# A change to a kernel

A Trainium2 kernel in raw Bass. Each change is traced through the code before it is run; then its result is given, and at the end why.

## The inputs

From the reference program:

~~~python
kernel_name = 'mk_seq_postln_d1_jaxref_r8_20e676'
_drawn_inputs = setup_inputs
def setup_inputs(seed: int=0):
    np.random.seed(seed)
    _w = jnp.asarray
    def _L0_attn_setup():
        import jax, jax.numpy as jnp
        import numpy as np
        N_HEAD = 32
        ROPE_BASE = 10000.0
        def _rope_cos_sin(T, n_elem, dtype):
            theta = 1.0 / ROPE_BASE ** (jnp.arange(0, n_elem, 2, dtype=dtype) / n_elem)
            seq_idx = jnp.arange(T, dtype=dtype)
            idx_theta = jnp.outer(seq_idx, theta)
            idx_theta2 = jnp.concatenate([idx_theta, idx_theta], axis=-1)
            return (jnp.cos(idx_theta2), jnp.sin(idx_theta2))
        def _apply_rope(x, cos, sin):
            d2 = x.shape[-1] // 2
            rot = jnp.concatenate([-x[..., d2:], x[..., :d2]], axis=-1)
            return x * cos + rot * sin
        key = jax.random.key(seed)
        k1, k2, k3, k4 = jax.random.split(key, 4)
        B, T, C = (1, 256, 512)
        s_in = 1.0 / np.sqrt(C)
        return {'x': jax.random.normal(k1, (B, T, C), jnp.float32), 'w_attn': jax.random.normal(k2, (3 * C, C), jnp.float32) * s_in, 'w_proj': jax.random.normal(k3, (C, C), jnp.float32) * s_in, 'adapter_wte': jax.random.normal(k4, (10, C), jnp.float32), 'gating': jnp.ones((1,), jnp.float32)}
    _L0_attn_in = _L0_attn_setup()
    def _L0_ffn_setup():
        import jax, jax.numpy as jnp
        import numpy as np
        TOP_K = 2
        SCALING = 32.0 / 64.0
        key = jax.random.key(seed)
        ks = jax.random.split(key, 6)
        Bsz, S, Din, Dout, R, E = (4, 256, 512, 512, 64, 16)
        x = jax.random.normal(ks[0], (Bsz, S, Din), dtype=jnp.float32)
        base_w = jax.random.normal(ks[1], (Dout, Din), dtype=jnp.float32) * 0.02
        base_b = jax.random.normal(ks[2], (Dout,), dtype=jnp.float32) * 0.02
        A = jax.random.normal(ks[3], (R, Din), dtype=jnp.float32) * (1.0 / np.sqrt(Din))
        B = jax.random.normal(ks[4], (E, Dout, R), dtype=jnp.float32) * 0.02
        router_w = jax.random.normal(ks[5], (E, Din), dtype=jnp.float32) * 0.02
        return {'x': x, 'base_w': base_w, 'base_b': base_b, 'A': A, 'B': B, 'router_w': router_w}
    _L0_ffn_in = _L0_ffn_setup()
    _d = {'L0_attn_x': _L0_attn_in['x'], 'L0_attn_w_attn': _L0_attn_in['w_attn'], 'L0_attn_w_proj': _L0_attn_in['w_proj'], 'L0_attn_adapter_wte': _L0_attn_in['adapter_wte'], 'L0_attn_gating': _L0_attn_in['gating'], 'L0_ffn_base_w': _L0_ffn_in['base_w'], 'L0_ffn_base_b': _L0_ffn_in['base_b'], 'L0_ffn_A': _L0_ffn_in['A'], 'L0_ffn_B': _L0_ffn_in['B'], 'L0_ffn_router_w': _L0_ffn_in['router_w']}
    _x0 = _d['L0_attn_x']
    _d['L0_attn_x'] = jax.random.normal(jax.random.fold_in(jax.random.key(seed), 1), (2, 1024, 512), dtype=_x0.dtype)
    del _x0
    return _d
def setup_inputs(seed=0):
    import zlib
    import numpy as np
    out = dict(_drawn_inputs(seed))
    spreads = {}
    factors = {'L0_ffn_base_b': 3.179}
    for name, (base, spread) in spreads.items():
        noise = np.random.default_rng([zlib.crc32(name.encode()), seed]).standard_normal(out[name].shape)
        drawn = base * np.exp(spread * noise) if base else spread * noise
        out[name] = jnp.asarray(drawn.astype(out[name].dtype))
    for name, factor in factors.items():
        out[name] = (out[name] * factor).astype(out[name].dtype)
    return out
~~~

## The kernel

This version passes the check below. Parts that the changes do not touch are left out, as marked.

~~~python
from contextlib import ExitStack
import concourse.bass as bass
from concourse import mybir
F32 = mybir.dt.float32
F32R = mybir.dt.float32r
I32 = mybir.dt.int32
ALU = mybir.AluOpType
ACT = mybir.ActivationFunctionType
AX = mybir.AxisListType
NB, T, C, H = 2, 1024, 512, 32
# ... lines 11 to 16 stand in the diff
NTT = T // TT
BANK = 512
HG = 4
GB = H // HG
G = NB * GB
QT = T // P
# ... lines 23 to 71 left out
NS = len(TILE_STEPS)
SCORE_BANKS = HG * NS
SCORE_BUFS, MAX_BUFS, PT_BUFS = 3, 4, 6
# ... lines 75 to 157 left out
NTC = NB * QT
# ... lines 159 to 167 left out
X_AT, ROUTER_AT = 25, (31, 33)
HIGH_X_AT, ROUTER_EXP_AT = 26, 35
# ... lines 170 to 176 stand in the diff
WEIGHTS_AT = {7: [(0, 0)], 8: [(0, 1)], 10: [(0, 2)], 11: [(1, 0)], 12: [(0, 3), (1, 1)], 13: [(1, 2)], 14: [(1, 3)]}
def runs(pick):
# ... lines 179 to 202 left out
def build(nc, d):
    with ExitStack() as ctx:
        def sem(name):
            return ctx.enter_context(nc.semaphore(name))
        def psum(name, cols, dt=F32):
            return ctx.enter_context(nc.psum_tensor(name, [P, cols], dt))
        def sb(stack, name, shape, dt=F32):
            return stack.enter_context(nc.sbuf_tensor(name, shape, dt))
# ... lines 211 to 221 left out
            v_all = sb(v, "v_all", [P, G, QT, HG * HD])
        b_low = sb(ctx, "b_low", [P, 4, CC, C], F32R)
        y_all = sb(ctx, "y_all", [P, CC, NB * T])
        with ExitStack() as a:
# ... lines 226 to 245 left out
            with ExitStack() as a0:
# ... lines 247 to 249 left out
            with ExitStack() as a1:
                asb = [sb(a1, f"asb{i}", [P, H, J]) for i in range(2)]
                pa = [sb(a1, f"pa{i}", [P, H, J]) for i in range(4)]
        bc = ctx.enter_context(ExitStack())
        with ExitStack() as e:
# ... lines 255 to 271 stand in the diff
        yts = sb(bc, "yts", [P, T])
        yv = sb(bc, "yv", [P, T])
        rspread = sb(bc, "rspread", [P, T])
        den = sb(bc, "den", [P, T // 32])
        rden = sb(bc, "rden", [P, T // 32])
        nq = sb(bc, "nq", [P, 2, P], F32R)
        def rows_of(buf, i, dt=F32R):
            dims = "p a t" if len(buf.shape) == 3 else "p a b c"
            flat = buf[:].rearrange(f"{dims} -> p ({dims[2:]})")
            return (flat if flat.dtype == dt else flat.bitcast(dt))[:, i * C:(i + 1) * C]
        yth, ytl = ([rows_of(qs[2], 2 * n + i).rearrange("p (c n) -> p c n", c=CC) for i in range(2)] for n in range(2))
        gth_end, gtl_end = (qs[2][:, i].rearrange("p (c n) -> p c n", c=8) for i in range(2))
        def x_parts(t, m):
# ... lines 285 to 292 stand in the diff
            return (gth_end, gtl_end) if isinstance(t, int) and t == NTC - 2 else (gth[:], gtl[:])
# ... lines 294 to 301 stand in the diff
            xth = [sb(c, f"xth{i}", [P, CC, P], F32R) for i in range(2)]
            xtl = [sb(c, f"xtl{i}", [P, CC, P], F32R) for i in range(2)]
            wbh1 = sb(c, "wbh1", [P, CC, C], F32R)
            gth, gtl = (sb(c, name, [P, 8, P], F32R) for name in ("gth", "gtl"))
            bias = sb(c, "bias", [P, C])
            gbuf = [sb(c, f"g{i}", [P, E, R]) for i in range(2)]
            outb = [sb(c, f"outb{i}", [P, C]) for i in range(2)]
# ... lines 309 to 314 stand in the diff
            return half(6 + use % 2) if use < EARLY[1] else half(SCORE_BUFS + use % MAX_BUFS)
        values_out = half(SCORE_BUFS + MAX_BUFS)
        def score_out(g, c):
            return half(LAST_BANKS[c % len(LAST_BANKS)] if g == G - 1 else (g * SCORE_BANKS + c) % SCORE_BUFS)
# ... lines 319 to 322 left out
        def ahead(value):
            return not isinstance(value, int) or value > 0
        def apart(eng, value):
            if not isinstance(value, int):
                eng.sem_inc(S("carrier"), 1)
        def S(name):
            if name not in s:
                s[name] = sem(name)
            return s[name]
        def three(pe, out, lh, ll, rh, rl, first, last):
            pe.matmul(out, lh, rh, start=first, stop=False)
            pe.matmul(out, ll, rh, start=False, stop=False)
            return pe.matmul(out, lh, rl, start=False, stop=last)
# ... lines 336 to 339 left out
        wT_d = d["w_attnT"].rearrange("(c p) n -> p c n", p=P)
        y_flat = y_all[:].rearrange("p c t -> p (c t)")
# ... lines 342 to 348 stand in the diff
        W_K, W_V = CC, CC + 1
        def x_quarter(c_):
            return (xs, x_raw)[c_ // 2][:, c_ % 2]
        W_PARTS = [tuple((wv if n0 == 2 * C else wq)[:, cs_, n0 % (2 * C):n0 % (2 * C) + C] for wq, wv in ((wqh, wvh), (wql, wvl)))
# ... lines 353 to 355 left out
        def issue_group(eng, g, slot, done, picks=(0, 1)):
            for pick in picks:
                dst, src = ((qs[slot], q_parts), (ks[slot], k_parts))[pick]
# ... lines 359 to 365 left out
        def _(sp):
            sp.nop().then_inc(S("pst0"), HEAD["pst0"])
            sp.nop().then_inc(S("pst1"), HEAD["pst1"])
            def load_w(i):
                cs_, n0 = W_PIECES[i]
                sp.dma_start(w_raw[:, cs_, n0:n0 + C], wT_d[:, cs_, n0:n0 + C]).then_inc(S(f"w{i}_ld"), 16)
            for c_ in range(CC):
                sp.dma_start(x_quarter(c_), xT_d[:, c_, 0:TT]).then_inc(S(f"x{c_}_ld" if c_ else "x_ld"), 16)
# ... lines 374 to 383 left out
            sp.dma_start(cmask[:, BANK - P:], d["cmask"]).then_inc(S("mask_ld"), 16)
# ... lines 385 to 396 left out
            def load_group(g, picks=(0, 1)):
                if g >= 3:
                    sp.wait_ge(S("score_full"), SCORE_BANKS * (g - 2))
# ... lines 400 to 443 left out
            def load_weight(n, c_):
                name, k0 = CW[n]
                sp.dma_start(wst[n][:, c_], d[name].rearrange("(c p) n -> p c n", p=P)[:, k0 + c_]).then_inc(S(f"cw{n}_{c_}_ld"), 16)
            def move_den(g, i):
                q0 = i * BANK
                sp.wait_ge(S("y_copied"), 2 * g + i + 1)
                if g > 0:
                    sp.wait_ge(S("den_inverted"), g)
                sp.dma_start(den[HALF * i:HALF * (i + 1)], yts[HD:P:VW, q0:q0 + BANK]).then_inc(S(f"den{i}_moved"), 16)
            def move_y(g, i):
                r0, q0 = HALF * (g % 2), i * BANK
                sp.wait_ge(S("y_copied"), 2 * g + i + 1)
# ... lines 456 to 470 left out
            def sp_group(g):
                if g == G - 1:
                    sp.wait_ge(S("max_read"), reads_before(MAX_TOTAL))
                    sp.dma_start(ar_raw, d["arT"].rearrange("(c p) n -> p c n", p=P)).then_inc(S("ar_ld"), 16)
# ... lines 475 to 501 left out
            def load_xin(t, m):
                if ahead(t - 1):
                    sp.wait_ge(S("x1_built"), t - 1)
                sp.dma_start(xin[m], x_d[bass.ds(t * P, P), :]).then_inc(S(f"xin{m}"), 16)
            def store_out(t, m):
                sp.wait_ge(S("out_built"), t + 1)
# ... lines 508 to 511 left out
            sp.dma_start(bias[:], d["base_b"].partition_broadcast(P)).then_inc(S("bias_ld"), 16)
# ... lines 513 to 523 left out
            for m in range(2):
                sp.wait_ge(S(f"ost{m}"), 16 * NTC // 2)
        @block.gpsimd
        def _(gp):
# ... lines 528 to 530 left out
            def remainder(tau, j):
                gp.wait_ge(S("part_high"), 4 * tau + j + 1)
                gp.tensor_tensor(part[j % 2][:, 1], rope[j % 2][:], part[j % 2][:, 0], ALU.subtract).then_inc(S("part_low"), 1)
            def divide(k, i):
# ... lines 535 to 544 left out
                gp.tensor_tensor(ydst, ydst, yv[:, q0:q0 + BANK], ALU.add).then_inc(S("y_added"), 1)
# ... lines 546 to 560 left out
            def split_y(t, m):
                if isinstance(t, int) and t == 0:
                    gp.wait_ge(S("y_added"), HEAD["y_added"] + 2 * CC)
                    gp.wait_ge(S("score_full"), (G - 2) * SCORE_BANKS)
# ... lines 565 to 571 left out
                gp.tensor_tensor(ytl[m], src, yth[m], ALU.subtract).then_inc(S("y_low"), 1)
# ... lines 573 to 586 left out
            def split_proj(c_):
                gp.wait_ge(S(f"cw0_{c_}_ld"), 16)
                gp.tensor_copy(wph[:, c_], wst[0][:, c_]).then_inc(S("wp_high"), 1)
                gp.wait_ge(S("wp_high"), c_ + 1)
                gp.tensor_tensor(wpl[:, c_], wst[0][:, c_], wph[:, c_], ALU.subtract).then_inc(S("wp_low"), 1)
            def mask_diagonal(g, i):
                hf, kbs = VALUE_STEPS[i]
                chunks = chunks_of(i)
                buf = pt[(NS * g + tile_of(i)) % PT_BUFS][:, chunks[0]:chunks[-1] + 1]
                gp.wait_ge(S("exp_done"), g * SCORE_BANKS + last_chunk(i) + 1)
# ... lines 597 to 622 left out
                    divide(g // 2 - 1, 0)
                    divide(g // 2 - 1, 1)
            for g in range(G):
# ... lines 626 to 637 stand in the diff
                if ahead(t - 1):
                    gp.wait_ge(S("g_transposed"), t - 1)
                gp.tensor_tensor(gbuf[m][:], comb[m][:].unsqueeze(2).to_broadcast([P, E, R]),
                                 hr[m][:].unsqueeze(1).to_broadcast([P, E, R]), ALU.mult).then_inc(S("g_built"), 1)
# ... lines 642 to 654 stand in the diff
            act.nop().then_inc(S("value_read"), HEAD["value_read"])
            act.nop().then_inc(S("x_high"), HEAD["x_high"])
            def w_high(i):
                cs_, n0 = W_PIECES[i]
                act.wait_ge(S(f"w{i}_ld"), 16)
                act.copy(W_PARTS[i][0], w_raw[:, cs_, n0:n0 + C]).then_inc(S("w_high"), 1)
            def x_high(tau, m, hf):
# ... lines 662 to 665 left out
                act.copy(xh[m][:, 2 * hf:2 * hf + 2], xs[:]).then_inc(S("x_high"), 1)
            def x_high_first(c_):
                act.wait_ge(S(f"x{c_}_ld" if c_ else "x_ld"), 16)
                act.copy(xh[0][:, c_], x_quarter(c_)).then_inc(S("x_high" if c_ % 2 else "x_high_even"), 1)
            def first(tau, j):
# ... lines 671 to 673 left out
                act.copy(part[j % 2][:, 0], rope[j % 2][:]).then_inc(S("part_high"), 1)
            def evac(tau, w, out, src):
                act.wait_ge(S("value_full"), NV * tau + w + 1)
                act.copy(out, src).then_inc(S("value_read"), 1)
            def exp_a(tau, a_):
                m = 4 * tau + a_
                act.wait_ge(S("adapter_shifted"), HEAD["adapter_shifted"] + m + 1)
                act.activation(asb[a_ % 2][:], asb[a_ % 2][:], ACT.Exp, scale=float(C) ** -0.5).then_inc(S("adapter_exp"), 1)
# ... lines 682 to 743 left out
            def evac_y(g, i):
# ... lines 745 to 748 left out
                act.copy(yts[:, i * BANK:(i + 1) * BANK], values_out).then_inc(S("y_copied"), 1)
            def hi_x(t, m):
                act.wait_ge(S("x1_transposed"), t + 1)
                if isinstance(t, int) and t == 0:
                    act.wait_ge(S("pv_done"), (G - 1) * NPV + READ_UP[LAST_OF_PT[0]])
                act.copy(x_parts(t, m)[0].rearrange("p c n -> p (c n)"), x_bank(t)).then_inc(S("x1_high"), 1)
            def hi_g(t):
                act.wait_ge(S("g_transposed"), t + 1)
                if isinstance(t, int) and t == NTC - 2:
                    act.wait_ge(S("proj_full"), NTC)
                for c0, nc_ in g_halves(t):
                    act.copy(expanded(t)[0][:, c0:c0 + nc_].rearrange("p c n -> p (c n)"),
# ... lines 761 to 768 stand in the diff
                if i == 0:
                    act.wait_ge(S("v_built"), g + 1)
# ... lines 771 to 774 left out
            def act_group(g):
                for c in range(SCORE_BANKS):
                    st, h = divmod(c, HG)
                    n, k = g * SCORE_BANKS + c, NS * g + st
# ... lines 779 to 783 left out
                    if c == COPY_AT[1] - SCORE_BANKS and g > 0:
# ... lines 785 to 795 left out
                    act.activation(pt[k % PT_BUFS][:, h], score_out(g, c), ACT.Exp,
                                   scale=float(HD) ** -0.5).then_inc(S("exp_done"), 1)
# ... lines 798 to 801 left out
            def act_c(j, m):
                sure = not isinstance(j, int)
# ... lines 804 to 815 left out
        def _(ve):
            ve.memset(cmask[:, 0:BANK - P], 0.0).then_inc(S("mask_cleared"), 1)
# ... lines 818 to 821 left out
            def w_low(i):
                cs_, n0 = W_PIECES[i]
                ve.wait_ge(S("w_high"), i + 1)
                ve.tensor_tensor(W_PARTS[i][1], w_raw[:, cs_, n0:n0 + C], W_PARTS[i][0], ALU.subtract).then_inc(S("w_low"), 1)
            def x_low(tau, m, hf):
                ve.wait_ge(S("x_high"), HEAD["x_high"] + 2 * tau + hf + 1)
                ve.tensor_tensor(xl[m][:, 2 * hf:2 * hf + 2], xs[:],
                                 xh[m][:, 2 * hf:2 * hf + 2], ALU.subtract).then_inc(S("x_low"), 1)
# ... lines 830 to 841 left out
            ve.tensor_tensor(atl[:].rearrange("p c (h j) -> p c h j", j=J),
                             at_raw[:].unsqueeze(2).to_broadcast([P, CC, 8, J]),
                             ath[:].rearrange("p c (h j) -> p c h j", j=J), ALU.subtract).then_inc(S("adapter_low"), 1)
# ... lines 845 to 847 left out
            def spread_adapter():
                ve.wait_ge(S("adapter_k_full"), 1)
                ve.tensor_copy(pat[0][:].rearrange("p a n -> p (a n)"), half(6)[0:80]).then_inc(S("adapter_k_copied"), 1)
# ... lines 851 to 863 left out
            def rotate(tau, u, j):
                n = 4 * tau + j
                ve.wait_ge(S("unit_full"), HEAD["unit_full"] + n + 1)
                if n < 8:
                    ve.wait_ge(S(f"cs{u}_ld"), 16)
# ... lines 869 to 881 left out
                ve.tensor_tensor(ro[:, 1], ro[:, 1], rtmp[1][:], ALU.add).then_inc(S("roped"), 1)
            def soft_shift(tau, a_):
# ... lines 884 to 889 left out
                ve.tensor_tensor(asb[a_ % 2][:], sc, asum[:, 0].unsqueeze(2).to_broadcast([P, H, J]),
                                 ALU.subtract).then_inc(S("adapter_shifted"), 1)
            def soft_scale(tau, a_):
                m, n = 4 * tau + a_, SOFT_TILE * tau + soft_before(a_, 1)
                ve.wait_ge(S("adapter_exp"), m + 1)
                ve.tensor_reduce(asum[:, 1], asb[a_ % 2][:], AX.X, ALU.add).then_inc(S("adapter_step"), 1)
# ... lines 896 to 923 left out
            def max_rows(g, use):
# ... lines 925 to 933 left out
                ve.scalar_tensor_tensor(out=mneg[:, :, 1], in0=rows, scalar=-1.0, in1=mneg[:, :, 0],
                                        op0=ALU.mult, op1=ALU.subtract).then_inc(S("max_negated"), 1)
# ... lines 936 to 997 left out
            for w in range(LEAD):
                max_bank(1, w, NMX + 1 + w)
# ... lines 1000 to 1005 stand in the diff
                    ve.wait_ge(S(f"cw{n}_{c_}_ld"), 16)
                    ve.tensor_copy(high, raw).then_inc(S("cweight_high"), 1)
                    ve.wait_ge(S("cweight_high"), CC * (n - 1) + c_ + 1)
                    ve.tensor_tensor(low, raw, high, ALU.subtract).then_inc(S("cweight_low"), 1)
            def lo_x(t, m):
                ve.wait_ge(S("x1_high"), t + 1)
                high, low = (part_.rearrange("p c n -> p (c n)") for part_ in x_parts(t, m))
                ve.tensor_tensor(low, x_bank(t), high, ALU.subtract).then_inc(S("x1_low"), 1)
            def lo_g(t):
                for i, (c0, nc_) in enumerate(g_halves(t)):
                    ve.wait_ge(S("g_high"), t + 1 + i)
                    high, low = (part_[:, c0:c0 + nc_].rearrange("p c n -> p (c n)") for part_ in expanded(t))
                    ve.tensor_tensor(low, bank[0][:, c0 * P:(c0 + nc_) * P], high, ALU.subtract).then_inc(S("g_low"), 1)
            def add_residual(t, m):
                ve.wait_ge(S("proj_full"), t + 1)
                ve.wait_ge(S(f"xin{m}"), 16 * ((t >> 1) + 1) if not isinstance(t, int) else 16 * (t // 2 + 1))
                ve.tensor_tensor(xin[m], xin[m], half(PROJ_BANK), ALU.add).then_inc(S("attn_summed"), 1)
            def add_ff(t, m):
                ve.wait_ge(S("ff_full"), t + 1)
                ve.wait_ge(S("x1_biased"), t + 1)
                ve.tensor_tensor(xb[m], xb[m], half(FF_BANK[m]), ALU.add).then_inc(S("ff_summed"), 1)
            def add_and_measure(j, m):
                sure = not isinstance(j, int)
                if sure or j < NTC:
                    add_residual(j, m)
                    ve.wait_ge(S("attn_summed"), j + 1)
                    ve.bn_stats(sm[:, 16:22], xin[m]).then_inc(S("x_measured"), 1)
            def measure_out(t, m):
                ve.wait_ge(S("ff_summed"), t + 1)
                apart(ve, t)
                ve.bn_stats(sm[:, 22:28], xb[m]).then_inc(S("out_measured"), 1)
            def finish(j, m, norm=True, choose=True):
                sure = not isinstance(j, int)
# ... lines 1039 to 1042 left out
                top, big, e_ = sm[:, 48:56], sm[:, 56:64], ex[1 - m][:, 0:E]
                def normed(n):
                    ve.wait_ge(S("norm_step"), k + n)
                def routed(n):
                    ve.wait_ge(S("route_step"), r + n)
                def iterate(n, part_):
# ... lines 1049 to 1053 left out
                    else:
                        ins = ve.scalar_tensor_tensor(out=y, in0=u, scalar=1.5, in1=y, op0=ALU.add, op1=ALU.mult)
                    ins.then_inc(S("norm_step"), 1)
                if norm:
                    if has_x:
                        ve.wait_ge(S("x_measured"), j + 1)
                        apart(ve, j)
                        ve.bn_aggr(sm[:, 28:30], sm[:, 16:22]).then_inc(S("x_aggregated"), 1)
                    if has_out:
                        ve.wait_ge(S("out_measured"), j - 2)
                        apart(ve, j)
                        ve.bn_aggr(sm[:, 30:32], sm[:, 22:28]).then_inc(S("out_aggregated"), 1)
                        ve.wait_ge(S("out_aggregated"), j - 2)
                    if has_x:
                        ve.wait_ge(S("x_aggregated"), j + 1)
                    var = sm[:, 28:32].rearrange("p (c s) -> p c s", s=2)[:, c0:c1, 1:2].rearrange("p c s -> p (c s)")
                    ve.tensor_scalar(v, var, EPS, None, ALU.add).then_inc(S("norm_step"), 1)
# ... lines 1071 to 1077 stand in the diff
                                     ).then_inc(S("norm_step"), 1)
                if choose:
                    routed(1)
                    ve.tensor_scalar(sm[:, 8 + o:9 + o], top[:, 0:1], -1.0, None, ALU.mult).then_inc(S("router_neg_max"), 1)
# ... lines 1082 to 1085 left out
                if choose:
                    ve.wait_ge(S("router_exp"), t + 1)
                    apart(ve, t + 1)
                    ve.max(big, ex[1 - m][:, 0:E + PADS]).then_inc(S("route_step"), 1)
                if norm:
                    iterate(1, 1)
                if choose:
                    routed(2)
                    ve.tensor_tensor(sm[:, 66:67], big[:, PADS:PADS + 1], big[:, PADS + 1:PADS + 2], ALU.add
                                     ).then_inc(S("route_step"), 1)
                    ve.match_replace(rest[:, 0:E + PADS], big, ex[1 - m][:, 0:E + PADS], 0.0).then_inc(S("route_step"), 1)
                if norm:
                    iterate(1, 2)
                if choose:
                    routed(3)
                    ve.scalar_tensor_tensor(out=sm[:, 67:68], in0=sm[:, 9 + o:10 + o], scalar=1e-6, in1=sm[:, 66:67],
                                            op0=ALU.mult, op1=ALU.add).then_inc(S("route_step"), 1)
                    routed(4)
                    ve.tensor_tensor(chosen[:], e_, rest[:, 0:E], ALU.subtract).then_inc(S("route_step"), 1)
                if norm:
                    iterate(2, 0)
                if choose:
                    routed(5)
                    ve.reciprocal(sm[:, 68:69], sm[:, 67:68]).then_inc(S("route_step"), 1)
                if norm:
                    iterate(2, 1)
                if choose:
                    routed(7)
                    if ahead(t - 1):
                        ve.wait_ge(S("g_built"), t - 1)
                    ve.tensor_scalar(comb[1 - m][:], chosen[:], sm[:, 68:69], 0.5, ALU.mult, ALU.mult).then_inc(S("combine"), 1)
                if norm:
# ... lines 1118 to 1125 stand in the diff
                    if sure or j >= 5:
                        ve.wait_ge(S(f"ost{1 - m}"), 16 * ((j - 3) >> 1))
                    ve.tensor_scalar(outb[1 - m][:], xb[1 - m], sm[:, 30:31], sm[:, 35:36], ALU.subtract, ALU.mult
                                     ).then_inc(S("out_built"), 1)
            def last_norm(m):
                t = NTC - 1
                k = [NORM_STEPS * (NTC + 2)]
# ... lines 1133 to 1136 left out
                v, y, u, h = (sm[:, n:n + 1] for n in (33, 35, 37, 38))
                ve.wait_ge(S("out_measured"), t + 1)
                ve.bn_aggr(sm[:, 30:32], sm[:, 22:28]).then_inc(S("out_aggregated"), 1)
                ve.wait_ge(S("out_aggregated"), t + 1)
                link(ve.tensor_scalar(v, sm[:, 31:32], EPS, None, ALU.add))
                link(ve.tensor_scalar(y.bitcast(I32), v.bitcast(I32), -0.5, float(0x5F3759DF), ALU.mult, ALU.add))
                link(ve.tensor_scalar(h, v, -0.5, None, ALU.mult))
                for _ in range(NEWTON):
                    link(ve.scalar_tensor_tensor(out=u, in0=y, scalar=h, in1=y, op0=ALU.mult, op1=ALU.mult))
                    link(ve.scalar_tensor_tensor(out=y, in0=u, scalar=1.5, in1=y, op0=ALU.add, op1=ALU.mult))
# ... lines 1147 to 1162 stand in the diff
            add_and_measure(1, 1)
            finish(1, 1, choose=False)
            finish(1, 1, norm=False)
            ve.wait_ge(S("pv_done"), G * NPV)
            lo_x(1, 1)
            split(3, range(0, CC - 1))
            finish(2, 0, norm=False)
# ... lines 1170 to 1175 stand in the diff
                sure = not isinstance(j, int)
                if not sure and j == NTC:
                    lo_x(j - 1, 1 - m)
                if not sure and j == NTC + 1:
                    lo_g(j - 2)
                if sure or j >= 3:
                    add_ff(j - 3, 1 - m)
                    measure_out(j - 3, 1 - m)
                if sure or 3 <= j < NTC:
                    lo_x(j - 1, 1 - m)
                if sure or 3 <= j <= NTC:
                    lo_g(j - 2)
                if sure or j >= 3:
                    add_and_measure(j, m)
                if not sure and j == NTC:
                    finish(j, m, norm=False)
# ... lines 1192 to 1197 stand in the diff
            last_norm((NTC - 1) % 2)
        @block.tensor
        def _(pe):
            pe.nop().then_inc(S("unit_full"), HEAD["unit_full"])
            pe.wait_ge(S("mask_cleared"), 1)
            for _ in range(WARM_UP):
                pe.matmul(half(7)[:, 0:BANK - P], cmask[:, 0:P], cmask[:, 0:BANK - P], start=True, stop=True)
            def adapter():
                pe.wait_ge(S("adapter_low"), 1)
                for i, (piece, bk) in enumerate(((W_K, 6), (W_V, 7))):
                    pe.wait_ge(S("w_low"), piece + 1)
                    high, low = W_PARTS[piece]
                    for c_ in range(CC):
                        last = three(pe, half(bk)[0:80], ath[:, c_], atl[:, c_], high[:, c_], low[:, c_], c_ == 0, c_ == CC - 1)
# ... lines 1212 to 1301 left out
            def score(g, c):
# ... lines 1303 to 1312 left out
                elif g == G - 1:
                    pe.wait_ge(S("exp_done"), n + 1 - len(LAST_BANKS))
                elif n >= SCORE_BUFS:
                    pe.wait_ge(S("exp_done"), n + 1 - SCORE_BUFS)
# ... lines 1317 to 1421 left out
            def weighted(g, i):
# ... lines 1423 to 1425 left out
                if i == 0 and g > 0:
                    pe.wait_ge(S("y_copied"), 2 * g)
                if i == LAST_VALUE[0] + 1:
                    pe.wait_ge(S("y_copied"), 2 * g + 1)
                if i in MASKED:
                    pe.wait_ge(S("diag_masked"), len(MASKED) * g + MASKED.index(i) + 1)
                else:
                    pe.wait_ge(S("exp_done"), g * SCORE_BANKS + last_chunk(i) + 1)
# ... lines 1434 to 1482 left out
            def proj(t, m, parts=range(CC)):
                if 0 in parts:
                    pe.wait_ge(S("y_low"), t + 1)
                    if ahead(t):
                        pe.wait_ge(S("attn_summed"), t)
                    if isinstance(t, int) and t == 2:
                        pe.wait_ge(S("router_exp"), 1)
                    pe.wait_ge(S("wp_low"), CC)
                for c_ in parts:
                    last = three(pe, half(PROJ_BANK), yth[m][:, c_], ytl[m][:, c_], wph[:, c_], wpl[:, c_], c_ == 0, c_ == CC - 1)
                if CC - 1 in parts:
                    last.then_inc(S("proj_full"), 1)
            def t_x(t, m):
                pe.wait_ge(S("x1_built"), t + 1)
                if ahead(t):
                    pe.wait_ge(S("x1_low"), t)
# ... lines 1499 to 1527 stand in the diff
            for g in range(G - 1):
                pe_group(g)
            pe_last()
            for i in range(NPV):
                if i == NPV - 1:
                    t_x(1, 1)
                if values_at(G - 1)[i] >= SCORE_BANKS:
                    weighted(G - 1, i)
            proj(2, 0)
            def t_g(t, m):
                pe.wait_ge(S("g_built"), t + 1)
                if ahead(t):
                    pe.wait_ge(S("g_low"), t)
                else:
                    pe.wait_ge(S("exp_done"), G * SCORE_BANKS)
                gf = gbuf[m][:].rearrange("p e r -> p (e r)")
# ... lines 1544 to 1562 stand in the diff
                    if isinstance(t, int) and t == NTC - 3 and c_ == LAST_TURNED:
                        t_x(t + 2, m)
                        t_g(t + 1, 1 - m)
                    if isinstance(t, int) and t == NTC - 2 and c_ == LAST_EXPANDED:
                        t_g(t + 1, 1 - m)
# ... lines 1568 to 1590 stand in the diff
def constants():
    import numpy as np
    theta = np.float32(1.0) / np.power(np.float32(10000.0), (np.arange(0, HD, 2, dtype=np.float32) / np.float32(HD)))
# ... lines 1594 to 1632 left out
~~~

## The check

Each version is built for the chip and then run in the instruction-level simulator with its race detector on. The run must end, and the outputs must be finite and agree with the reference within bounds. A version can fail by a data race, a semaphore race, a deadlock, NaN or inf, wrong values, a read of memory that it has not written, or a refusal by the build. The simulator fills memory that was never written with NaN and refuses most reads of bytes that still belong to an earlier tile.

## Change 1, to the kernel above

~~~diff
--- before.py
+++ after.py
@@ -11,6 +11,7 @@
 HD = C // H
 J = 10
 E, R = 16, 64
+AR = R + E
 P = 128
 CC = C // P
 TT = 512
@@ -170,7 +171,8 @@
 SPLIT_Y_AT = [20, 28]
 SPLIT_GROUPS = [8, 9, 11, 13]
 SPLIT_AT = 28
-PROJ_BANK, X_BANK, ROUTER_BANK, FF_BANK = 4, 5, 2, (7, 6)
+PROJ_BANK, X_BANK, BASE_PAIR, FF_BANK = 4, 5, 1, (7, 6)
+LEFT = (AR + C) // 2
 LAST_EXPANDED, LAST_TURNED = 5, 6
 WARM_UP = 6
 CW = [("w_projT", 0), ("base_wT", 0), ("B_T", 0), ("B_T", CC)]
@@ -255,17 +257,19 @@
             first_excess = sb(e, "first_excess", [P, HG, BANK])
         wph = sb(bc, "wph", [P, CC, C], F32R)
         wpl = sb(bc, "wpl", [P, CC, C], F32R)
-        arh = sb(bc, "arh", [P, CC, R + E], F32R)
         hr = [sb(bc, f"hr{i}", [P, R]) for i in range(2)]
         ex = [sb(bc, f"ex{i}", [P, E + 8]) for i in range(2)]
         sm = sb(bc, "sm", [P, 72])
         rest = sb(bc, "rest", [P, E + 8])
         chosen = sb(bc, "chosen", [P, E])
         comb = [sb(bc, f"comb{i}", [P, E]) for i in range(2)]
-        arl = sb(bc, "arl", [P, CC, R + E], F32R)
-        sb(bc, "spare", [P, 704 - 2 * R - 6 * E - 24 - 72 - CC * (R + E)])
+        sb(bc, "spare", [P, 2 * CC * AR + 704 - 2 * R - 6 * E - 24 - 72 - CC * (R + E)])
         qs, ks = [None] * 3, [None] * 3
         for i in range(3):
+            if i == 1:
+                with ExitStack() as e:
+                    wf_high = sb(e, "wf_high", [P, CC, AR + C], F32R)
+                    wf_low = sb(e, "wf_low", [P, CC, LEFT], F32R)
             qs[i] = sb(bc, f"qs{i}", [P, 2, T], F32R)
             ks[i] = sb(bc, f"ks{i}", [P, 2, T], F32R)
         vb = [sb(bc, f"vb{i}", [P, QT, HG, VW]) for i in range(2)]
@@ -285,8 +289,8 @@
             return xth[m][:], xtl[m][:]
         def x_bank(t):
             return half(FF_BANK[1] if isinstance(t, int) and t == 0 else X_BANK)
-        def router_bank(t):
-            return half(PROJ_BANK if isinstance(t, int) and t == 0 else ROUTER_BANK)
+        def router_of(t):
+            return half(PROJ_BANK)[:, 0:AR] if isinstance(t, int) and t == 0 else base_left[:, 0:AR]
         def g_halves(t):
             return [(0, CC), (CC, CC)] if isinstance(t, int) and t == NTC - 1 else [(0, 2 * CC)]
         def expanded(t):
@@ -294,8 +298,7 @@
         xin = [rows_of(vb[0], i, F32) for i in range(2)]
         ar_raw = cmask[:, 0:CC * (R + E)].rearrange("p (c n) -> p c n", c=CC)
         x1, xb = ([v_all[:].rearrange("p g q n -> p (g q n)")[:, (2 * n + i) * C:(2 * n + i + 1) * C] for i in range(2)] for n in range(2))
-        wfh, wfl, wbh0 = (buf[:].rearrange("p r t -> p (r t)").rearrange("p (c n) -> p c n", c=CC)
-                          for buf in (qs[1], ks[1], ks[2]))
+        wbh0 = ks[2][:].rearrange("p r t -> p (r t)").rearrange("p (c n) -> p c n", c=CC)
         with ExitStack() as b:
             pt = [sb(b, f"pt{i}", [P, HG, BANK]) for i in range(PT_BUFS)]
         with ExitStack() as c:
@@ -309,6 +312,8 @@
         bank = [psum(f"bank{i}", 2 * 512) for i in range(4)]
         def half(i, dt=None):
             return bank[i // 2][:, 512 * (i % 2):512 * (i % 2) + 512]
+        base_left, base_right = bank[BASE_PAIR][:, BANK - LEFT:BANK], bank[BASE_PAIR][:, BANK:BANK + AR + C - LEFT]
+        base_out = bank[BASE_PAIR][:, BANK - LEFT + AR:BANK - LEFT + AR + C]
         def max_out(use):
             if EARLY[1] <= use <= NMX:
                 return half(LATE_BANKS[(use - EARLY[1]) % MAX_BUFS])
@@ -342,7 +347,8 @@
         v_flat = v_all[:].rearrange("p g q n -> p (g q n)")
         wst = [v_flat[:, i * CC * C:(i + 1) * CC * C].rearrange("p (c n) -> p c n", c=CC) for i in range(4)]
         wbl0, wbl1 = (b_low[:, n] for n in (2, 3))
-        WEIGHTS = [(wph[:], wpl[:]), (wfh, wfl), (wbh0, wbl0), (wbh1[:], wbl1)]
+        WEIGHTS = {2: (wbh0, wbl0), 3: (wbh1[:], wbl1)}
+        wf_right = b_low[:, 1, :, LEFT - AR:]
         w_raw = y_flat[:, 0:CC * 3 * C].rearrange("p (c n) -> p c n", c=CC)
         x_raw = y_flat[:, CC * 3 * C:CC * 3 * C + 2 * TT].rearrange("p (c n) -> p c n", c=2)
         W_PIECES = [(slice(c_, c_ + 1), 0) for c_ in range(CC)] + [(slice(0, CC), C), (slice(0, CC), 2 * C)]
@@ -626,12 +632,13 @@
                 gp_group(g)
             gp.wait_ge(S("pv_done"), NPV * G)
             def add_bias(t, m):
-                gp.wait_ge(S("x1_built"), t + 1)
-                if ahead(t - 1):
-                    gp.wait_ge(S("out_built"), t - 1)
                 if isinstance(t, int) and t == 0:
+                    gp.wait_ge(S("x1_built"), 1)
                     gp.wait_ge(S("bias_ld"), 16)
-                gp.tensor_tensor(xb[m], x1[m], bias[:], ALU.add).then_inc(S("x1_biased"), 1)
+                    gp.tensor_tensor(xb[m], x1[m], bias[:], ALU.add).then_inc(S("x1_biased"), 1)
+                    return
+                gp.wait_ge(S("base_added"), t)
+                gp.tensor_tensor(xb[m], xb[m], bias[:], ALU.add).then_inc(S("x1_biased"), 1)
             def expand(t, m):
                 gp.wait_ge(S("combine"), t + 1)
                 gp.wait_ge(S("hidden"), t + 1)
@@ -642,13 +649,16 @@
             def gp_c(j, m):
                 if not isinstance(j, int) or 1 <= j <= NTC:
                     expand(j - 1, 1 - m)
-                    add_bias(j - 1, 1 - m)
+                if isinstance(j, int) and j == 1:
+                    add_bias(0, 0)
                 if isinstance(j, int) and j == 3:
                     divide(CHUNKS - 1, 0)
                     divide(CHUNKS - 1, 1)
                     gp.wait_ge(S("y_added"), HEAD["y_added"] + 2 * CHUNKS)
                 if not isinstance(j, int) or 2 <= j < NTC - 2:
                     split_y(j + 2, m)
+                if not isinstance(j, int) or 2 <= j <= NTC:
+                    add_bias(j - 1, 1 - m)
             drive_tiles(gp, gp_c)
         @block.scalar
         def _(act):
@@ -761,8 +771,8 @@
                              bank[0][:, c0 * P:(c0 + nc_) * P]).then_inc(S("g_high"), 1)
             def router_exp(t, m):
                 act.wait_ge(S("router_neg_max"), t + 1)
-                act.copy(hr[m][:], router_bank(t)[:, 0:R]).then_inc(S("hidden"), 1)
-                act.activation(ex[m][:, 0:E], router_bank(t)[:, R:R + E], ACT.Exp, bias=sm[:, 8 + 2 * m:9 + 2 * m], scale=1.0,
+                act.copy(hr[m][:], router_of(t)[:, 0:R]).then_inc(S("hidden"), 1)
+                act.activation(ex[m][:, 0:E], router_of(t)[:, R:AR], ACT.Exp, bias=sm[:, 8 + 2 * m:9 + 2 * m], scale=1.0,
                                accum_out=sm[:, 9 + 2 * m:10 + 2 * m]).then_inc(S("router_exp"), 1)
             def copy_excess(g, i):
                 use = use_of(g, slots_with(excess, g)[i])
@@ -1000,6 +1010,23 @@
             ve.wait_ge(S("value_full"), NV * TILES)
             for g in range(G):
                 ve_group(g)
+            def split_base():
+                n = LEFT - AR
+                for c_ in range(CC):
+                    raw = wst[1][:, c_]
+                    ve.wait_ge(S(f"cw1_{c_}_ld"), 16)
+                    ve.tensor_copy(wf_high[:, c_, AR:], raw).then_inc(S("cweight_high"), 1)
+                    ve.wait_ge(S("cweight_high"), c_ + 1)
+                    ve.tensor_tensor(wf_low[:, c_, AR:], raw[:, 0:n], wf_high[:, c_, AR:LEFT], ALU.subtract)
+                    ve.tensor_tensor(wf_right[:, c_], raw[:, n:], wf_high[:, c_, LEFT:], ALU.subtract
+                                     ).then_inc(S("cweight_low"), 1)
+            def add_base(t, m):
+                ve.wait_ge(S("base_full"), t)
+                if ahead(t - 1):
+                    ve.wait_ge(S("out_built"), t - 1)
+                else:
+                    ve.wait_ge(S("x1_built"), t + 1)
+                ve.tensor_tensor(xb[m], x1[m], base_out, ALU.add).then_inc(S("base_added"), 1)
             def split(n, pieces=range(CC)):
                 for c_ in pieces:
                     high, low, raw = WEIGHTS[n][0][:, c_], WEIGHTS[n][1][:, c_], wst[n][:, c_]
@@ -1071,7 +1098,7 @@
                 if choose:
                     ve.wait_ge(S("router_full"), t + 1)
                     apart(ve, t + 1)
-                    ve.max(top, router_bank(t)[:, R:R + E]).then_inc(S("route_step"), 1)
+                    ve.max(top, router_of(t)[:, R:AR]).then_inc(S("route_step"), 1)
                 if norm:
                     normed(1)
                     ve.tensor_scalar(y.bitcast(I32), v.bitcast(I32), -0.5, float(0x5F3759DF), ALU.mult, ALU.add
@@ -1118,8 +1145,9 @@
                     iterate(2, 2)
                     normed(NORM_STEPS)
                 if has_x:
+                    if not sure and j == 2:
+                        ve.wait_ge(S("x1_biased"), 1)
                     if ahead(j - 1):
-                        ve.wait_ge(S("x1_biased"), j - 1)
                         ve.wait_ge(S("x1_transposed"), j - 1)
                     ve.tensor_scalar(x1[m], xin[m], sm[:, 28:29], sm[:, 34:35], ALU.subtract, ALU.mult).then_inc(S("x1_built"), 1)
                 if has_out:
@@ -1147,16 +1175,16 @@
                 ve.wait_ge(S(f"ost{m}"), 16 * (t >> 1))
                 ve.tensor_scalar(outb[m][:], xb[m], sm[:, 30:31], y, ALU.subtract, ALU.mult).then_inc(S("out_built"), 1)
             ve.wait_ge(S("score_full"), (G - 1) * SCORE_BANKS)
-            split(1)
+            split_base()
             add_and_measure(0, 0)
             finish(0, 0, choose=False)
             ve.wait_ge(S("ar_ld"), 16)
-            ve.tensor_copy(arh[:], ar_raw).then_inc(S("ar_high"), 1)
+            ve.tensor_copy(wf_high[:, :, 0:AR], ar_raw).then_inc(S("ar_high"), 1)
             for i in range(2):
                 ve.memset(ex[i][:, E:E + PADS], PAD).then_inc(S("padded"), 1)
             ve.wait_ge(S("padded"), 2)
             ve.wait_ge(S("ar_high"), 1)
-            ve.tensor_tensor(arl[:], ar_raw, arh[:], ALU.subtract).then_inc(S("ar_low"), 1)
+            ve.tensor_tensor(wf_low[:, :, 0:AR], ar_raw, wf_high[:, :, 0:AR], ALU.subtract).then_inc(S("ar_low"), 1)
             invert(G - 2)
             split(2)
             lo_x(0, 0)
@@ -1170,6 +1198,7 @@
             lo_g(0)
             split(3, range(CC - 1, CC))
             invert(G - 1)
+            add_base(1, 1)
             add_and_measure(2, 0)
             finish(2, 0, choose=False)
             def ve_c(j, m):
@@ -1192,6 +1221,8 @@
                     finish(j, m, choose=False)
                 elif sure or j >= 3:
                     finish(j, m, choose=sure or j < NTC)
+                if sure or 3 <= j <= NTC:
+                    add_base(j - 1, 1 - m)
             drive_tiles(ve, ve_c)
             add_ff(NTC - 1, (NTC - 1) % 2)
             measure_out(NTC - 1, (NTC - 1) % 2)
@@ -1499,29 +1530,51 @@
                 for c_ in range(CC):
                     last = pe.transpose(x_bank(t)[:, c_ * P:(c_ + 1) * P], x1[m][:, c_ * P:(c_ + 1) * P], ident[:])
                 last.then_inc(S("x1_transposed"), 1)
-            def ar(t, m, parts=range(CC)):
-                pe.wait_ge(S("x1_low"), t + 1)
-                if ahead(t):
-                    pe.wait_ge(S("router_exp"), t)
-                if ahead(t):
-                    pe.wait_ge(S("hidden"), t)
-                if isinstance(t, int) and t == 0:
-                    pe.wait_ge(S("attn_summed"), 2)
-                if isinstance(t, int) and t == 1:
-                    pe.wait_ge(S("exp_done"), G * SCORE_BANKS)
+            def first_router(parts):
+                pe.wait_ge(S("x1_low"), 1)
+                pe.wait_ge(S("attn_summed"), 2)
                 pe.wait_ge(S("ar_low"), 1)
-                high, low = x_parts(t, m)
+                high, low = x_parts(0, 0)
                 for c_ in parts:
-                    last = three(pe, router_bank(t)[:, 0:R + E], high[:, c_], low[:, c_], arh[:, c_], arl[:, c_],
+                    last = three(pe, router_of(0), high[:, c_], low[:, c_], wf_high[:, c_, 0:AR], wf_low[:, c_, 0:AR],
                                  c_ == 0, c_ == CC - 1)
                 if CC - 1 in parts:
                     last.then_inc(S("router_full"), 1)
+            def first_base():
+                pe.wait_ge(S("y_copied"), 2 * G)
+                pe.wait_ge(S("cweight_low"), CC)
+                out = half(FF_BANK[0])
+                high, low = x_parts(0, 0)
+                for c_ in range(CC):
+                    pe.matmul(out, high[:, c_], wf_high[:, c_, AR:], start=c_ == 0, stop=False)
+                    pe.matmul(out, low[:, c_], wf_high[:, c_, AR:], start=False, stop=False)
+                    pe.matmul(out[:, 0:LEFT - AR], high[:, c_], wf_low[:, c_, AR:], start=False, stop=False)
+                    pe.matmul(out[:, LEFT - AR:], high[:, c_], wf_right[:, c_], start=False, stop=False)
+            def left(t, m):
+                pe.wait_ge(S("x1_low"), t + 1)
+                if isinstance(t, int) and t == 1:
+                    pe.wait_ge(S("exp_done"), G * SCORE_BANKS)
+                    pe.wait_ge(S("ar_low"), 1)
+                    pe.wait_ge(S("cweight_low"), CC)
+                else:
+                    pe.wait_ge(S("base_added"), t - 1)
+                    pe.wait_ge(S("router_exp"), t)
+                    pe.wait_ge(S("hidden"), t)
+                high, low = x_parts(t, m)
+                for c_ in range(CC):
+                    last = three(pe, base_left, high[:, c_], low[:, c_], wf_high[:, c_, 0:LEFT], wf_low[:, c_], c_ == 0, c_ == CC - 1)
+                last.then_inc(S("router_full"), 1)
+            def right(t, m):
+                high, low = x_parts(t, m)
+                for c_ in range(CC):
+                    last = three(pe, base_right, high[:, c_], low[:, c_], wf_high[:, c_, LEFT:], wf_right[:, c_], c_ == 0, c_ == CC - 1)
+                last.then_inc(S("base_full"), 1)
             def first_tiles(c):
                 if c == X_AT:
                     t_x(0, 0)
                 if c in ROUTER_AT:
                     half_ = ROUTER_AT.index(c)
-                    ar(0, 0, range(2 * half_, 2 * half_ + 2))
+                    first_router(range(2 * half_, 2 * half_ + 2))
                 for t in range(2):
                     if c in PROJ_AT[t]:
                         proj(t, t, [n for n in range(CC) if PROJ_AT[t][n] == c])
@@ -1544,19 +1597,12 @@
                 for c_ in range(8):
                     last = pe.transpose(bank[0][:, c_ * P:(c_ + 1) * P], gf[:, c_ * P:(c_ + 1) * P], ident[:])
                 last.then_inc(S("g_transposed"), 1)
-            def base(t, m):
-                if ahead(t - 1):
-                    pe.wait_ge(S("ff_summed"), t - 1)
-                elif isinstance(t, int) and t == 0:
-                    pe.wait_ge(S("y_copied"), 2 * G)
-                pe.wait_ge(S("cweight_low"), CC)
-                high, low = x_parts(t, m)
-                for c_ in range(CC):
-                    three(pe, half(FF_BANK[m]), high[:, c_], low[:, c_], wfh[:, c_], wfl[:, c_], c_ == 0, False)
             def delta(t, m):
                 if isinstance(t, int) and t == NTC - 3:
                     pe.wait_ge(S("x1_low"), t + 2)
                 pe.wait_ge(S("g_low"), t + 1)
+                if ahead(t - 1):
+                    pe.wait_ge(S("ff_summed"), t - 1)
                 pe.wait_ge(S("cweight_low"), 3 * CC)
                 high, low = expanded(t)
                 for c_ in range(8):
@@ -1568,23 +1614,24 @@
                     if isinstance(t, int) and t == NTC - 1 and c_ == CC:
                         pe.wait_ge(S("g_low"), t + 2)
                     wbh, wbl = ((wbh0, wbl0), (wbh1, wbl1))[c_ // CC]
-                    last = three(pe, half(FF_BANK[m]), high[:, c_], low[:, c_], wbh[:, c_ % CC], wbl[:, c_ % CC], False, c_ == 7)
+                    last = three(pe, half(FF_BANK[m]), high[:, c_], low[:, c_], wbh[:, c_ % CC], wbl[:, c_ % CC],
+                                 c_ == 0 and not (isinstance(t, int) and t == 0), c_ == 7)
                 last.then_inc(S("ff_full"), 1)
             def pe_c(j, m):
                 sure = not isinstance(j, int)
                 if not sure and j == 1:
-                    ar(1, 1)
+                    left(1, 1)
                     t_g(0, 0)
-                    base(1, 1)
-                    base(0, 0)
+                    right(1, 1)
+                    first_base()
                     delta(0, 0)
                 if sure or 3 <= j < NTC:
                     t_x(j - 1, 1 - m)
                     t_g(j - 2, m)
                     proj(j, m)
                 if sure or 3 <= j <= NTC:
-                    ar(j - 1, 1 - m)
-                    base(j - 1, 1 - m)
+                    left(j - 1, 1 - m)
+                    right(j - 1, 1 - m)
                 if sure or j >= 3:
                     delta(j - 2, m)
             drive_tiles(pe, pe_c)
~~~

### Trace

1. The hunks in order.
 - Constants: `AR`=80; `ROUTER_BANK` gives way to `BASE_PAIR`=1 (halves 2 and 3); `LEFT`=(80+512)//2=296.
 - SBUF: `arh` and `arl` go, `spare` grows, `wf_high`/`wf_low` overlay slot 1 of `qs`/`ks`.
 - Views: `router_of`, `base_left`, `base_right`, `base_out`, `WEIGHTS` as a dict, `wf_right` in `b_low[:, 1]`.
 - GpSimd: `add_bias` works in place on `xb` after `base_added`, and moves to the end of `gp_c`.
 - Scalar: `router_exp` reads `router_of`.
 - Vector: `split_base`, `add_base` (`base_full`, `base_added`), the x1 guard changes, ar splits go to `wf_*`.
 - Tensor: `first_router`, `first_base`, `left`, `right` replace `ar` and `base`; `delta` gains the `ff_summed` wait and `start`.

2. Space in floats. Old run: 320+128+48+72+24+16+32+320+64=1024. New spare: 640+704-128-96-24-72-320=704, and 128+48+72+24+16+32+704=1024. `qs[0]` onward does not move. `wf_high` is 4*592=2368 and `wf_low` 4*296=1184, 3552 together, against 4096 for `qs[1]`+`ks[1]`. It fits without reaching slot 2.

3. Is slot 1 dead when `split_base` writes it? G=16; slot 1 served groups 2..14 by thirds, slot 2 group 13, slot 0 group 15. `ve.wait_ge(S("score_full"), (G - 1) * SCORE_BANKS)` precedes `split_base()` and covers group 14. Closed. `hr`, `ex`, `sm` and the rest shift down within a region whose printed writers all run in the tail; `hr`/`ex`/`sm` already lived beside it.

4. Does `wf_right` destroy something? `v_all` is 16*8*64=8192 floats per partition in the closed stack `v`, and `b_low`, the next allocation, is 4*4*512=8192. So `b_low[:, n]` lies on `wst[n]`, the pattern that `wbl0` and `wbl1` use. `wf_right[:, c_]` is columns 216..511 of `wst[1][:, c_]`, exactly where `raw[:, n:]` is read (n=216): an elementwise same-address update. The copy that reads all of raw is awaited by `cweight_high` c_+1. `x1` and `xb` fill v_flat 0..2047 only, which is `wst[0]`. No printed view shares 2048..4095.

5. Shapes in `split_base`: `wf_low[:, c_, AR:]` 216, raw 216, `wf_high[:, c_, AR:LEFT]` 216; second op 296, 296, 592-296=296. The outputs are F32R. The first subtraction has no increment. Can PE read `wf_low` too early? The next Vector instruction carries `cweight_low`; the Trainium skill (TensorE page) gives VectorE a strict FIFO and the VectorE page says the next operation starts only once the previous pipeline has emptied, so its completion increment follows the earlier write. What that page warns about is a same-engine read without a wait, and here the two operations share no written bytes.

6. Counts: `cweight_high` reaches 4 after `split_base`; `split(2)` waits 4*1+c_+1=5..8, `split(3)` 9..12. `cweight_low` reaches 12 for `delta`. All agree.

7. PSUM columns. `base_left` = bank[1][:, 216:512], 296 wide, half 2 only; `base_right` = [512:808], half 3 only. Each matmul stays in one bank. `base_out` = [296:808]: 216 base columns from left, then 296 from right, in order. A Vector read across two banks is allowed (advanced page), and `lo_g` reads 1024 columns of `bank[0]`. Each half has one group with its own start, so no bits are cleared under another group.

8. First use of halves 2 and 3: scores used 0..2 and `LAST_BANKS`, maxima 3..6. `left(1, 1)` waits `exp_done` G*SCORE_BANKS; the last exponentials follow the maxima and the ACT excess copies in order. Tile 0 routes through half 4, so `left(1)` dropping `router_exp` 1 loses nothing: `proj(2, 0)` keeps that wait, and `hidden` precedes it on ACT.

9. Steady bank guards, t=2: `left` waits `base_added` 1, `router_exp` 2, `hidden` 2, so both readers of half 2 are done, and `right` follows on PE under the same guard for half 3. Could ACT's `router_exp(t)` read half 2 while `add_base(t)` reads it, a collision? `finish(t+1)` with choose waits `router_exp` t+1 before `add_base(t)`. For t=1 that is `finish(2, 0, norm=False)`; for t=NTC-1=15 it is the `j == NTC` call. Closed in all three. PE writing half 3 during `ve.max` on half 2 touches another bank.

10. FF banks. `first_base` starts half 7 after `y_copied` 2*G; 512, 512, 216 and 296 columns accumulate; `delta(0, 0)` uses start False. Other tiles start at c_=0, after `ff_summed` t-1: t=2 needs 1, t=15 needs 14, freeing tile t-2's bank. t=1 uses half 6, last read as `x_bank(0)`; `left(1)` waited `x1_low` 2.

11. `xb` and `x1`. t=0: GpSimd writes `xb[0]` as before. t=1: `add_base` waits `base_full` 1 and `x1_built` 2. `xb[1]` lies on `wst[0][:, 3]`, which GpSimd read in `split_proj`; PE's `proj` waits `wp_low` CC and Vector had `proj_full`, so that read is over. t=2 at j=3: `out_built` 1, produced by `finish(3)` just before; t=15 needs 14, produced in `finish(16)`. RAW on `x1` for t≥2 is ordered through `x1_built`, transpose, `x1_low` and `base_full`.

12. Removed wait `x1_biased` j-1. For j=2 the reader is GpSimd's `add_bias(0)`, kept by `ve.wait_ge(S("x1_biased"), 1)`. For j≥3 the reader of x1[j-2] is `add_base(j-2)` on Vector itself, issued in `ve_c(j-1)` or before the loop, with awaited Vector work after it. PE's read stays behind `x1_transposed`.

13. Deadlock, start: PE `left(1)` needs `x1_low` 2 from `lo_x(1, 1)`, issued before anything that needs `router_full` 2. `right(1)` precedes `delta(0, 0)`, so `add_base(1, 1)` is met while PE waits for `split(3)`, already issued. `expand(0)` precedes any `base_added` wait.

14. Middle j: PE `left(j-1)` needs `base_added` j-2 from `ve_c(j-1)`; `ve_c(j)` needs `ff_full` j-2 from `pe_c(j-1)` and `x1_biased` j-2 from `gp_c(j-2)`. GpSimd's `split_y(j+2)` comes before its wait for `base_added` j-1. gp_c(3)'s `divide` needs `invert(G - 1)`, issued before `add_base(1, 1)`. No cycle.

15. End: `delta(13)` contains `t_x(15)`, needing `x1_built` 16 from `ve_c(15)`, whose router input `left(14)` is already issued. `delta(14)` contains `t_g(15)`, needing `combine` 16 from the early `finish` at j=16, fed by `left(15)`, issued. `add_bias(15)` runs at gp_c(16), and the final `add_ff(15)` gets `x1_biased` 16.

16. X parts: `right(t)` and `left(t)` sit on PE before `t_x(t+2)`, also for t=13 with `t_x(15)` inside `delta(13)`. `hi_x` overwrites only after that transpose.

17. No fault was found. The riskiest new access is `add_base` reading halves 2 and 3 beside ACT and PE; it is closed by the `router_exp` wait in `finish` and by `pe.wait_ge(S("base_added"), t - 1)`. Residual doubt: the body of `drive_tiles` and the constants `LAST_BANKS` are left out, and the subtraction without its own increment relies on in-order completion. The forecast is a pass.

Verdict before the run: it passes the check (chance of passing: 83 in 100).

### Result

The version passed the check. It also gave the right result on a Trainium2 chip.

## Why change 1 passed

A near version failed with a data race:

~~~text
RaceCondition: Single-core race (core 0)
WRITE(v_all) without proper synchronization with prior op READ(v_all) which is DVE instruction #1654, but this WRITE is only synchronized with DVE instructions through #1652.
Prior Instruction I-5748 : DVE TensorScalarPtr out=[dt.float32@outb0_set:[[512, 128], [1, 512]]] in=[dt.float32@v_all_set+1024:[[8192, 128], [1, 512]], dt.float32@sm_set+30:[[72, 128], [1, 1]], dt.float32@sm_set+35:[[72, 128], [1, 1]]] op0=AluOpType.subtract reverse0=False op1=AluOpType.mult reverse1=False apply_transpose=False is_tensor_scalar_addr=False is_scalar_tensor_tensor=False is_tensor_tensor_scan=False negate_second_output=False  update:S[out_built]++1
[cut]
~~~

From that version to this one:

~~~diff
--- before.py
+++ after.py
@@ -1023,5 +1023,8 @@
             def add_base(t, m):
                 ve.wait_ge(S("base_full"), t)
-                ve.wait_ge(S("x1_built"), t + 1)
+                if ahead(t - 1):
+                    ve.wait_ge(S("out_built"), t - 1)
+                else:
+                    ve.wait_ge(S("x1_built"), t + 1)
                 ve.tensor_tensor(xb[m], x1[m], base_out, ALU.add).then_inc(S("base_added"), 1)
             def split(n, pieces=range(CC)):
~~~

The tightest new access is `add_base` writing `xb[m]`. Tile t shares that buffer with tile t-2, and the last reader of the old contents is the `out_built` `tensor_scalar` in `finish(t+1)`, issued on the same Vector queue shortly before. `ve.wait_ge(S("out_built"), t - 1)` covers it: tile t-2's output is increment t-1, so t=2 waits for 1 and t=15 for 14. For t=1 no output has read `xb[1]`, and the `x1_built` branch suffices.

The near version waited for `base_full` t and `x1_built` t+1, and neither wait depends on that `out_built` instruction; `x1_built` t+1 is raised before it. Its message names that read: I-5748, `v_all_set+1024`, which is `xb[0]` ((2+0)*512), updating `out_built`. It is DVE #1654, while the write is ordered only through #1652. The cut text does not name the writer; it is likely `add_base` of an even tile.

The deciding rule comes from the message: Vector queue order alone does not order a write after an earlier Vector read. The Trainium skill's VectorE page says the next operation waits for the pipe to empty, but adds that one that is not held starts earlier, and warns that the drain is no fence, measured for read-after-write. The near version on a chip: not run. Before the change, GpSimd wrote `xb` behind its own `out_built` t-1 wait.

The trace in hindsight. The forecast was right. Step 11 decided it: it counted `out_built` 1 for t=2 and 14 for t=15, the wait whose absence failed the near version. Step 17 ranked the PSUM reads of `add_base` as riskiest.

Step 8 is false in "maxima 3..6": `half(6 + use % 2)` also puts early maxima in half 7, and `LATE_BANKS` adds banks whose values are left out. Its claim about the order of excess copies rested on left-out lines, as did step 3's assignment of groups to slots. Step 5 overstates the VectorE page in "starts only once the previous pipeline has emptied": the page adds that an operation that is not held starts earlier. The pass leaves no reported race or wrong value from these or from step 5's subtraction without its own increment.

To carry over. When a buffer's writer moves onto the engine that also last read it, check that the new writer still waits, directly or through another engine, on that reader's own semaphore with the right tile count, or on a compute instruction issued after that reader on the same engine (a later `nop` or `sem_inc` is no completion signal), or follows an explicit drain; an earlier increment from the same queue does not cover it.
